# A change to a kernel

A Trainium2 kernel in raw Bass. Each change is traced through the code before it is run; then its result is given, and at the end why.

## The inputs

From the reference program:

~~~python
kernel_name = 'mk_hybrid_d4_jaxref_r8_8521d3'
~~~

The reference program's inputs, by name, type and shape:

~~~text
L0_attn_a_X: float32 [8, 512, 128]
L0_attn_a_Wq: float32 [128, 128]
L0_attn_a_Wv: float32 [128, 128]
L0_attn_a_q_norm_w: float32 [16, 8]
L0_attn_a_v_norm_w: float32 [16, 8]
L0_attn_b_Wq: float32 [128, 128]
L0_attn_b_Wk: float32 [128, 128]
L0_attn_b_Wv: float32 [128, 128]
L0_ffn_gate_w: float32 [8, 128]
L0_ffn_expert_bias: float32 [8]
L0_ffn_w_up: float32 [8, 512, 128]
L0_ffn_w_down: float32 [8, 128, 512]
L1_attn_a_Wqkv: float32 [128, 384]
L1_attn_a_bqkv: float32 [384]
L1_attn_a_Wout: float32 [128, 128]
L1_attn_a_bout: float32 [128]
L1_attn_b_Wk: float32 [128, 128]
L1_attn_b_Wq: float32 [128, 128]
L1_attn_b_Wv: float32 [128, 128]
L1_ffn_Wg: float32 [128, 8]
L1_ffn_bg: float32 [8]
L1_ffn_W1: float32 [8, 128, 512]
L1_ffn_b1: float32 [8, 512]
L1_ffn_W2: float32 [8, 512, 128]
L1_ffn_b2: float32 [8, 128]
L2_attn_a_Wq: float32 [128, 128]
L2_attn_a_bq: float32 [128]
L2_attn_a_Wk: float32 [128, 128]
L2_attn_a_bk: float32 [128]
L2_attn_a_Wv: float32 [128, 128]
L2_attn_a_bv: float32 [128]
L2_attn_a_Wo: float32 [128, 128]
L2_attn_a_bo: float32 [128]
L2_attn_b_w_qkv: float32 [128, 384]
L2_attn_b_w_proj: float32 [128, 128]
L2_attn_b_b_proj: float32 [128]
L2_attn_b_ln_gamma: float32 [128]
L2_attn_b_ln_beta: float32 [128]
L2_ffn_w_gate: float32 [352, 128]
L2_ffn_w_up: float32 [352, 128]
L2_ffn_w_down: float32 [128, 352]
L3_attn_a_qkv_w: float32 [384, 128]
L3_attn_a_qkv_b: float32 [384]
L3_attn_a_proj_w: float32 [128, 128]
L3_attn_a_proj_b: float32 [128]
L3_attn_b_w_norm_in: float32 [128]
L3_attn_b_w_norm_out: float32 [128]
L3_attn_b_router_w1: float32 [128, 64]
L3_attn_b_router_w2: float32 [64, 3]
L3_attn_b_router_b2: float32 [3]
L3_attn_b_ttt_w1: float32 [128, 32]
L3_attn_b_ttt_b1: float32 [32]
L3_attn_b_ttt_w2: float32 [32, 32]
L3_attn_b_ttt_b2: float32 [32]
L3_attn_b_lambdas: float32 [8]
L3_attn_b_slr_wq1: float32 [128, 32]
L3_attn_b_slr_wq2: float32 [128, 32]
L3_attn_b_slr_wk1: float32 [128, 32]
L3_attn_b_slr_wk2: float32 [128, 32]
L3_attn_b_slr_wv: float32 [128, 32]
L3_attn_b_slr_wo: float32 [32, 128]
L3_attn_b_slr_lam: float32 []
L3_attn_b_landmarks: float32 [64, 128]
L3_attn_b_mix_w: float32 [256, 128]
L3_attn_b_bus_compress: float32 [128, 128]
L3_attn_b_bus_expand: float32 [128, 128]
L3_attn_b_bus_publish: float32 [128, 128]
L3_ffn_w_gate: float32 [352, 128]
L3_ffn_w_up: float32 [352, 128]
L3_ffn_w_down: float32 [128, 352]
~~~

## The kernel

This version passes the check below. Parts that the changes do not touch are left out, as marked.

~~~python
import math
from contextlib import ExitStack
import numpy as np
import concourse.bass as bass
from concourse import mybir
FP32 = mybir.dt.float32
BF16 = mybir.dt.bfloat16
I32 = mybir.dt.int32
U32 = mybir.dt.uint32
ALU = mybir.AluOpType
ACT = mybir.ActivationFunctionType
AX = mybir.AxisListType
B, S, D = 8, 512, 128
P = 128
NT = B * S // P
TB = S // P
H, HD = 16, 8
# ... lines 18 to 32 left out
        self.sem, self.base, self.per = sem, PRIME, 0
    def begin(self, per):
        self.per = per
# ... lines 36 to 39 left out
    def upto(self, n):
        return self.base + n
# ... lines 42 to 46 left out
    def link(self, ins):
        self.k += 1
        ins.then_inc(self.s.sem, 1)
        self.eng.wait_ge(self.s.sem, self.s.at(self.i, self.k))
        if self.passed is not None:
            self.eng.sem_inc(self.passed, 1)
# ... lines 53 to 61 left out
    def sb(self, name, shape, dt=FP32):
        return self.ctx.enter_context(self.nc.sbuf_tensor(name, shape, dt))
# ... lines 64 to 75 left out
        self.sem, self.count = core.ctx.enter_context(core.nc.semaphore(name)), 0
# ... lines 77 to 104 left out
def load_stage(core, dram):
    nc = core.nc
    core.pool_passed = core.ctx.enter_context(nc.semaphore("pool_passed"))
    core.w = {}
    core.X = core.sb("X", [P, NT, D])
    core.XN = core.sb("XN", [P, NT, D])
    core.XNT = core.sb("XNT", [P, NT * P])
    core.identf = core.sb("identf", [P, P])
    core.identb = core.sb("identb", [P, P], BF16)
    core.mask_qk = core.sb("mask_qk", [P, P], BF16)
    core.mask_kq = core.sb("mask_kq", [P, P], BF16)
    core.half_ident = core.sb("half_ident", [P, 2, P], BF16)
    core.half_qk = core.sb("half_qk", [P, 2, P], BF16)
    core.ones_rows = core.sb("ones_rows", [24, S], BF16)
    core.pick_rows = core.sb("pick_rows", [3 * 32, B, P], BF16)
    core.keep_kq = core.sb("keep_kq", [P, P])
    core.ones = core.sb("ones", [P, P])
    core.iota8 = core.sb("iota8", [P, 8])
    core.minus_half = core.sb("minus_half", [P, 8])
    core.w_inT = core.sb("w_inT", [P, 2 * HID])
    core.w_outT = core.sb("w_outT", [P, 3, D])
    core.onesb = core.sb("onesb", [P, P], BF16)
    core.earlier = core.sb("earlier", [P, P], BF16)
    core.rank8 = core.sb("rank8", [P, 8])
    core.tri8 = core.sb("tri8", [P, 8, 8])
    core.iota_blocks = core.sb("iota_blocks", [P, ROUTED])
    core.zeros = core.sb("zeros", [P, D])
    core.rows_in = nc.dram_tensor("rows_in", [2 * ROUTED * P, D], FP32).ap()
    core.rows_out = nc.dram_tensor("rows_out", [2 * ROUTED * P, D], FP32).ap()
    core.cleared = Landed(core, "rows_cleared")
    core.clears = 4
    core.scattered = [Landed(core, f"scattered{h}") for h in range(2)]
    core.fetched = [Landed(core, f"fetched{k}") for k in range(3)]
    core.stored = [Landed(core, f"rows_stored{h}") for h in range(2)]
    core.gathered = [Landed(core, f"gathered{b}") for b in range(B)]
    core.room_up = core.sb("room_up", [P, 8, S])
    core.room_down = core.sb("room_down", [P, 8, TB, D])
    core.pieces_stored = [Landed(core, f"{n}_pieces_stored") for n in "qk"]
    core.stack_ready = [Landed(core, f"stack_ready{half}") for half in range(2)]
    core.max_placed = [Landed(core, f"max_placed{half}") for half in range(2)]
    core.ones_placed = Landed(core, "ones_placed")
    core.loads2 = core.ctx.enter_context(nc.semaphore("weights2_loaded"))
    core.work_base = None
    made = core.ctx.enter_context(nc.semaphore("constants_made"))
    done = core.ctx.enter_context(nc.semaphore("x_loaded"))
    core.loads = core.ctx.enter_context(nc.semaphore("weights_loaded"))
    core.dram, core.loads2_count = dram, 0
    dram_now = {name: src for name, src in dram.items() if name not in LATER}
    core.loads_pending = 16 * (len(dram_now) - 1)
    for name, src in dram_now.items():
        if name != "X":
            core.w[name] = core.sb(name, [P if n == 0 else x for n, x in enumerate(src.shape)])
    with nc.Block() as block:
        @block.sync
        def _(sp):
            sp.dma_start(core.X[:, :, :], token_view(dram["X"])).then_inc(done, 16)
            for name, src in dram_now.items():
                if name != "X":
                    dst = core.w[name][tuple(slice(0, x) for x in src.shape)]
                    sp.dma_start(dst, src).then_inc(core.loads, 16)
# ... lines 165 to 228 left out
def norm_stage(core, name):
    nc = core.nc
    with ExitStack() as ctx:
# ... lines 232 to 236 left out
        sig = core.begin(dve_step=1, stats_ready=1, rstd_ready=1, norm_ready=1, pool_norm_ready=1, normT_in_psum=1,
                         normT_ready=1)
        dve_step, stats_ready, rstd_ready, norm_ready, pool_norm_ready, normT_in_psum, normT_ready = sig
# ... lines 240 to 245 left out
        def normalise(eng, b, tiles):
            eng.wait_ge(rstd_ready.sem, rstd_ready.upto(b + 1))
# ... lines 248 to 252 left out
        def _(dve):
            ch = Chain(dve_step, dve, 0)
            for b in range(B + 1):
                u = b % 2
                if b < B:
# ... lines 258 to 265 left out
                    dve.tensor_scalar(var[:, u, :], mv[:, u, :, 1], LN_EPS, None, ALU.add).then_inc(stats_ready.sem, 1)
# ... lines 267 to 270 left out
        def _(pool):
            for b in range(B):
                u = b % 2
                pool.wait_ge(stats_ready.sem, stats_ready.upto(b + 1))
                if b >= 2:
                    pool.wait_ge(norm_ready.sem, norm_ready.upto(b - 1))
                pool.tensor_tensor(rstd[:, u, :], var[:, u, :], core.minus_half[:, 0:TB], ALU.pow).then_inc(rstd_ready.sem, 1)
# ... lines 278 to 290 left out
        def _(act):
            for b in range(B):
                act.wait_ge(normT_in_psum.sem, normT_in_psum.upto(b + 1))
                act.activation(core.XNT[:, b * S:(b + 1) * S], ps[:, b % 4, :], ACT.Copy).then_inc(normT_ready.sem, 1)
    for s in sig[1:]:
        s.per = B
    core.end(1, sig)
class RowNorm:
    def __init__(self, core, sb, banks):
        self.core, self.banks = core, banks
# ... lines 301 to 305 left out
        self.sig = core.begin(row_stats_ready=B, row_rstd_ready=B, row_bias_ready=B, row_norm_ready=B, rowT_in_psum=B, rowT_ready=B)
        self.stats_ready, self.rstd_ready, self.bias_ready, self.norm_ready, self.T_in_psum, self.T_ready = self.sig
    def statistics(self, dve, ch, b):
# ... lines 309 to 315 left out
        dve.tensor_scalar(self.var[:, tiles], self.mv[:, tiles, 1], LN_EPS, None, ALU.add).then_inc(self.stats_ready.sem, 1)
    def roots(self, pool, b):
        tiles = slice(b * TB, (b + 1) * TB)
        pool.wait_ge(self.stats_ready.sem, self.stats_ready.upto(b + 1))
        pool.tensor_tensor(self.rstd[:, tiles], self.var[:, tiles], self.core.minus_half[:, 0:TB], ALU.pow).then_inc(self.rstd_ready.sem, 1)
    def shifts(self, dve, b):
        tiles = slice(b * TB, (b + 1) * TB)
        dve.wait_ge(self.rstd_ready.sem, self.rstd_ready.upto(b + 1))
# ... lines 324 to 338 left out
    def read_transposes(self, act, b):
        act.wait_ge(self.T_in_psum.sem, self.T_in_psum.upto(b + 1))
        act.activation(self.core.XNT[:, b * S:(b + 1) * S], self.banks[b % len(self.banks)], ACT.Copy).then_inc(self.T_ready.sem, 1)
    def wait_T(self, eng, b):
        eng.wait_ge(self.T_ready.sem, self.T_ready.upto(b + 1))
    def end(self):
        self.core.end(1, self.sig)
# ... lines 346 to 350 left out
def heads_attention_stage(core, name, w, wo=None, bo=None, qk_bias=None, v_bias=None, rope=None, eps=0.0,
                          out_norm=None, grouped=False):
    nc = core.nc
    scale = 1.0 if grouped else 1.0 / math.sqrt(HD)
    causal = not grouped
# ... lines 356 to 359 left out
    NC = len(k_chunks)
    L = 2 * NC
    QUADS = 4
    STEPS = QUADS * L
    ALL = B * STEPS
    width = [sum(S - first_q[k] for k in c) for c in k_chunks]
    VW = HD + 1
# ... lines 367 to 370 left out
    with ExitStack() as ctx:
        def sb(n, shape, dt=FP32):
            return ctx.enter_context(nc.sbuf_tensor(f"{name}_{n}", shape, dt))
# ... lines 374 to 382 left out
        v1 = [x[:, :, 0:H * VW].rearrange("p t (h c) -> p t h c", c=VW) for x in v_row]
# ... lines 384 to 392 left out
        ao = [sb(f"ao{u}", [P, TB, D]) for u in range(2 if grouped else 1)]
        if projected:
            aoT = sb("aoT", [P, S])
        y = sb("y", [P, TB, D])
        if out_normed:
            stats = sb("stats", [P, TB, 6])
            mv = sb("mv", [P, TB, 2])
            var = sb("var", [P, TB])
# ... lines 401 to 406 stand in the diff
        ps_t = psum("ps_t", [P, 2, S])
        ps_v = psum("ps_v", [P, S])
        ps_x = psum("ps_x", [P, S])
        ps_xb = ps_x[:, :].bitcast(BF16)
# ... lines 411 to 420 stand in the diff
        if grouped:
            flat_stored = own.enter_context(nc.semaphore(f"{name}_flat_stored"))
            regrouped = [own.enter_context(nc.semaphore(f"{name}_{n}_regrouped")) for n in "qk"]
        block = ctx.enter_context(nc.Block())
        def steps():
            for T in range(-2 * STEPS, ALL + L + 3):
                yield T, T // STEPS, T // L % QUADS, T % L
        def named(table, T):
            return [n for n, at in table.items() if at == T + 2 * STEPS]
        counted = {n: n - 2 for n in range(2, B)} if grouped else {2: 0, 3: 1, 4: 2, 5: 7, 6: 8, 7: 9}
        rooted = {n: n - 1 for n in range(2, B)} if grouped else {2: 1, 3: 3, 4: 4, 5: 8, 6: 9, 7: 10}
        shifted = {n: n for n in range(2, B)} if grouped else {2: 1, 3: 7, 4: 8, 5: 9, 6: 10, 7: 11}
        normed = {n: L + 2 * n for n in range(2, B)} if grouped else {2: 5, 3: 9, 4: 25, 5: 27, 6: 29, 7: 31}
        split_at = 5 if grouped else 2
        def spare_uses(b, g, l):
            if g == 0:
# ... lines 437 to 443 left out
                if l == 3 and 0 <= b - 1 < B:
                    yield "back", QUADS * b - 1
# ... lines 446 to 456 left out
            if g > 0 and l == 3 and 0 <= b < B:
                yield "back", QUADS * b + g - 1
            if g == 3 and l == 1 and 0 <= b + 1 < B:
                yield "max", 2 * (b + 1)
        use = {}
        for T, b, g, l in steps():
            for what in spare_uses(b, g, l):
                use[what] = len(use)
        def in_spare(eng, what, n):
            eng.wait_ge(spare_ready.sem, spare_ready.upto(use[what, n] + 1))
# ... lines 467 to 469 left out
        def split(eng, ch, n, a, k):
            t0, t1 = turn[a][0][:, :], turn[a][1][:, :]
            p0, p1, p2 = [x[:, :] for x in piece[a]]
            whole = rope is not None or grouped
            if k == 0 and rope is not None:
                eng.wait_ge(spare_read.sem, spare_read.upto(use["qk"[a] + "_swapped", n] + 1))
                ch.link(eng.tensor_tensor(t0, t0, t1, ALU.add))
            if k == 1:
                if grouped:
                    eng.wait_ge(regrouped[a], 64 * (n + 1))
                elif rope is None:
                    eng.wait_ge(spare_read.sem, spare_read.upto(use["qk"[a], n] + 1))
# ... lines 482 to 494 left out
        def _(sp):
# ... lines 496 to 504 left out
            def place_stack(n, half):
                for a in range(2):
                    sp.wait_ge(pieces_stored[a].sem, pieces_stored[a].after(PLACES * (n + 1)))
                if n >= 2:
                    sp.wait_ge(scoresT_ready.sem, scoresT_ready.upto((n - 2) * STEPS + (2 * half + 2) * L))
# ... lines 510 to 513 left out
            def place_max(n):
                b, half = n // 2, n % 2
                sp.wait_ge(spare_read.sem, spare_read.upto(use["max", n] + 1))
# ... lines 517 to 519 left out
            def regroup(n, a):
                sp.wait_ge(spare_read.sem, spare_read.upto(use["qk"[a], n] + 1))
# ... lines 522 to 531 left out
            for T, b, g, l in steps():
                if g == 0 and l == 0 and 0 <= b + 1 < B:
                    place_stack(b + 1, 1)
                if grouped and g == 0 and 0 <= b + 2 < B and l in (1, 3):
                    regroup(b + 2, l // 2)
                if T == -2 * STEPS:
# ... lines 538 to 549 left out
        def _(pe):
# ... lines 551 to 567 left out
            def scores(n):
                b, g, l = n // STEPS, n // L % QUADS, n % L
# ... lines 570 to 586 left out
                                               core.half_qk[r, h, :], start=False, stop=(h == 1), skip_group_check=True)
                    off += keys[qt]
                mm.then_inc(scores_ready.sem, 1)
            def values(n):
                G, c = n // NC, n % NC
                b, g = G // QUADS, G % QUADS
                pe.wait_ge(probs_ready.sem, probs_ready.upto(2 * n + 2))
                if causal:
# ... lines 595 to 601 stand in the diff
                for kt in k_chunks[c]:
                    w_k = S - first_q[kt]
                    for a in range(4):
                        col = (4 * g + a) * VW
                        mm = pe.matmul(ps_v[32 * a:32 * a + 32, first_q[kt]:S], v_row[b % 2][:, kt, col:col + 32],
                                       e[:, a, off:off + w_k], start=(kt == 0), stop=(kt == TB - 1), skip_group_check=True)
                    off += w_k
                mm.then_inc(pv_ready.sem, 1)
            def spare(what, n):
                pe.wait_ge(spare_read.sem, spare_read.upto(use[what, n]))
                if what == "q":
                    rows.wait_T(pe, n)
                if what in ("q", "q_swapped", "k", "k_swapped"):
                    k = ("q", "q_swapped", "k", "k_swapped").index(what) if rope is not None else "qk".index(what)
                    mm = pe.matmul(ps_x[:, :], w[:, k * P:(k + 1) * P], core.XNT[:, n * S:(n + 1) * S], start=True, stop=True)
                elif what == "v":
                    k = 4 if rope is not None else 2
                    for t in range(TB):
                        mm = pe.matmul(ps_x[:, t * P:(t + 1) * P], core.XNT[:, n * S + t * P:n * S + (t + 1) * P],
                                       w[:, k * P:(k + 1) * P], start=True, stop=True)
                elif what == "max":
# ... lines 623 to 626 left out
                elif what == "back":
                    pe.wait_ge(pv_read.sem, pv_read.upto(n + 1))
                    for t in range(TB):
                        mm = pe.transpose(ps_x[:, t * P:(t + 1) * P], oT[:, t * P:(t + 1) * P], core.identf[:, :])
                elif what == "attnT":
                    for t in range(TB):
                        mm = pe.transpose(ps_x[:, t * P:(t + 1) * P], ao[0][:, t, :], core.identf[:, :])
                else:
                    for t in range(TB):
                        mm = pe.matmul(ps_x[:, t * P:(t + 1) * P], aoT[:, t * P:(t + 1) * P], wo[:, :], start=True, stop=True)
# ... lines 637 to 639 left out
            for T, b, g, l in steps():
                for n in named(normed, T):
                    rows.transposes(pe, n)
                if T == 0:
                    pe.wait_ge(v_zeroed.sem, v_zeroed.upto(2))
# ... lines 645 to 647 left out
                if T % 2 == 0 and 0 <= T + 3 * L < ALL:
                    scores(T + 3 * L)
                    scores(T + 3 * L + 1)
# ... lines 651 to 655 left out
        def _(act):
            def exponentials(T, b, g, l):
# ... lines 658 to 660 left out
                if n >= 3:
                    act.wait_ge(pv_ready.sem, pv_ready.upto(n - 2))
                act.activation(probs(n % 3, c, 0)[:, 2 * p:2 * p + 2, :], ps_t[:, :, 0:width[c]],
                               ACT.Exp, scale=scale).then_inc(probs_ready.sem, 1)
            def read_group(G):
                act.wait_ge(pv_ready.sem, pv_ready.upto(NC * (G + 1)))
                if G > 0:
                    in_spare(act, "back", G - 1)
                act.activation(oT[:, :], ps_v[:, :], ACT.Copy).then_inc(pv_read.sem, 1)
            def read_projection(what, n):
                a = "qk".index(what)
                in_spare(act, what, n)
                if grouped:
                    if n >= 1:
                        act.wait_ge(flat_stored, 16 * (2 * n - 1 + a))
                    act.activation(flat[a][:, :], ps_x[:, :], ACT.Copy).then_inc(spare_read.sem, 1)
                else:
# ... lines 678 to 689 stand in the diff
            for T, b, g, l in steps():
                for n in named(normed, T):
                    rows.normalise(act, n)
                    rows.read_transposes(act, n)
                if T == -STEPS:
                    act.wait_ge(v_zeroed.sem, v_zeroed.upto(2))
                if 0 <= T < ALL:
                    exponentials(T, b, g, l)
                if g == 0 and rope is None and 0 <= b + 2 < B and l in (0, 2):
                    read_projection("qk"[l // 2], b + 2)
                if g == 1 and l == 0 and projected and 0 <= b - 1 < B:
                    in_spare(act, "attnT", b - 1)
                    act.activation(aoT[:, :], ps_x[:, :], ACT.Copy).then_inc(spare_read.sem, 1)
                if g == 1 and l == 3 and 0 <= b < B or g == 3 and l == 2 and 0 <= b + 1 < B:
                    n = 2 * b + 1 if g == 1 else 2 * (b + 1)
                    in_spare(act, "max", n)
                    if n >= 1:
                        act.wait_ge(max_placed[(n - 1) % 2].sem, max_placed[(n - 1) % 2].after(2 * ((n - 1) // 2 + 1)))
                    act.activation(mT[:, :], ps_xb[0:24, 0:S], ACT.Copy).then_inc(spare_read.sem, 1)
                if l == 2 and 0 <= QUADS * b + g - 1 < QUADS * B:
                    read_group(QUADS * b + g - 1)
# ... lines 711 to 723 stand in the diff
            rows.roots(pool, 1)
            for u in range(2):
                pool.memset(v_row[u][:, :, :], 1.0).then_inc(v_zeroed.sem, 1)
            ch = Chain(pool_step, pool, 0)
            def keep(T, b, g, l):
                c, p = l // 2, l % 2
                pool.wait_ge(probs_ready.sem, probs_ready.upto(T + 1))
                e = probs(T // 2 % 3, c, 0)[:, 2 * p:2 * p + 2, :]
                off = 0
                for kt in k_chunks[c]:
                    here = e[:, :, off:off + P]
                    kept = pool.affine_select(out=here, in_=here, compare_op=ALU.is_ge, fill=0.0, base=0,
# ... lines 736 to 741 stand in the diff
                x = core.XN[:, n * TB:(n + 1) * TB, :]
                pool.tensor_tensor(x, x, over_tokens(bo[:, :]), ALU.add).then_inc(bias_added.sem, 1)
            def finish_output(n):
                x = (core.XN if grouped else core.X)[:, n * TB:(n + 1) * TB, :]
                if out_normed or grouped:
                    pool.wait_ge(out_ready.sem, out_ready.upto(n + 1))
                else:
                    pool.wait_ge(spare_read.sem, spare_read.upto(use["out", n] + 1))
# ... lines 750 to 752 left out
                pool.tensor_tensor(x, x, y[:, :, :], ALU.add).then_inc(out_read.sem, 1)
            for T, b, g, l in steps():
                for n in named(rooted, T):
                    rows.roots(pool, n)
                if T == split_at - 2 * STEPS:
                    for k in range(6):
                        split(pool, ch, 0, 0, k)
                if causal and 0 <= T < ALL:
                    keep(T, b, g, l)
# ... lines 762 to 767 stand in the diff
                if g == 3 and l == 0 and out_normed and 0 <= b < B:
                    add_bias(b)
                if g == 3 and l == 3 and 0 <= b - 1 < B:
                    finish_output(b - 1)
            if out_normed:
                pool.wait_ge(stats_ready.sem, stats_ready.upto(B))
                pool.tensor_tensor(rstd[:, :], var[:, :], core.minus_half[:, 0:TB], ALU.pow).then_inc(rstd_ready.sem, 1)
            finish_output(B - 1)
            pool_step.per = ch.k
        @block.vector
        def _(dve):
            ch = Chain(dve_step, dve, 0)
            def maxima(n):
                b, g, l = n // STEPS, n // L % QUADS, n % L
# ... lines 782 to 788 left out
            def split_maxima(n):
                b, half = n // 2, n % 2
                dve.wait_ge(scores_read.sem, scores_read.upto(b * STEPS + (2 * half + 2) * L))
                if n >= 1:
                    in_spare(dve, "max", n - 1)
                src = negm[:, :, :, 4 * half:4 * half + 4]
                for k in range(3):
                    place = m_piece[:, :, :, k, :]
                    e = dve.tensor_copy(place, src)
# ... lines 798 to 802 left out
                    ch.link(dve.tensor_tensor(dst, src, place, ALU.subtract))
                    src = dst
            def rotate(what, n):
# ... lines 806 to 809 left out
                dve.scalar_tensor_tensor(turn[a][k][:, :], ps_x[:, :], qk_bias[:, 2 * a + k:2 * a + k + 1], rope[:, k, :],
                                         ALU.add, ALU.mult).then_inc(spare_read.sem, 1)
            def subtract_first(what, n):
# ... lines 813 to 816 left out
                dve.tensor_tensor(turn[a][1][:, :], ps_x[:, :], piece[a][0][:, :], ALU.subtract).then_inc(spare_read.sem, 1)
            def weighted(G):
                in_spare(dve, "back", G)
                pv = ps_x[:, :].rearrange("p (t h c) -> p t h c", t=TB, c=32)
# ... lines 821 to 826 left out
                c = G % QUADS * 32
                if projected and c == 0 and G > 0:
                    in_spare(dve, "attnT", G // QUADS - 1)
                dve.tensor_tensor(ao[G // QUADS % len(ao)][:, :, c:c + 32].rearrange("p t (h d) -> p t h d", d=HD),
                                  pv[:, :, :, 0:HD], r, ALU.mult).then_inc(spare_read.sem, 1)
            def ungroup(n, k):
                i, j = k // 4, k % 4
                if k == 0:
                    dve.wait_ge(spare_read.sem, spare_read.upto(use["back", QUADS * n + 3] + 1))
                    if n >= 1:
                        dve.wait_ge(out_read.sem, out_read.upto(n))
                src = ao[n % 2][:, :, :].rearrange("p k (t i d) -> p t k i d", t=4, i=4)[32 * j:32 * j + 32, :, :, i, :]
                dst = y[:, :, :].rearrange("p t (k j d) -> p t k j d", k=4, j=4)[32 * i:32 * i + 32, :, :, j, :]
                e = dve.tensor_copy(dst, src)
                if k == len(UNGROUP_AT) - 1:
                    e.then_inc(out_ready.sem, 1)
            def add_output(n):
                in_spare(dve, "out", n)
                po = ps_x[:, :].rearrange("p (t d) -> p t d", t=TB)
                if n >= 1:
                    dve.wait_ge(out_read.sem, out_read.upto(n))
                if not out_normed:
                    dve.tensor_tensor(y[:, :, :], po, bo[:, :].rearrange("p (a d) -> p a d", a=1).broadcast_to([P, TB, D]),
                                      ALU.add).then_inc(spare_read.sem, 1)
                    return
                dve.wait_ge(bias_added.sem, bias_added.upto(n + 1))
                dve.tensor_tensor(y[:, :, :], core.XN[:, n * TB:(n + 1) * TB, :], po, ALU.add).then_inc(spare_read.sem, 1)
                dve.wait_ge(spare_read.sem, spare_read.upto(use["out", n] + 1))
# ... lines 855 to 860 left out
                dve.tensor_scalar(var[:, :], mv[:, :, 1], LN_EPS, None, ALU.add).then_inc(stats_ready.sem, 1)
            def normalise(n):
                dve.wait_ge(rstd_ready.sem, rstd_ready.upto(n + 1))
                for t in range(TB):
                    e = dve.tensor_scalar(y[:, t, :], y[:, t, :], mv[:, t, 0:1], rstd[:, t:t + 1], ALU.subtract, ALU.mult)
                e.then_inc(out_ready.sem, 1)
# ... lines 867 to 870 left out
            for T, b, g, l in steps():
                if l == 4 and 0 <= QUADS * b + g - 1 < QUADS * B:
                    weighted(QUADS * b + g - 1)
                if g == 1 and l == 2 and projected and 0 <= b - 1 < B:
                    add_output(b - 1)
                if 0 <= T + 3 * L < ALL:
                    maxima(T + 3 * L)
                if g == 0 and 0 <= b + 2 < B:
                    if rope is not None and l in (0, 1, 2, 5):
                        rotate({0: "q", 1: "q_swapped", 2: "k", 5: "k_swapped"}[l], b + 2)
                    if rope is None and not grouped and l in (0, 2):
                        subtract_first("qk"[l // 2], b + 2)
                if T == -2 * STEPS + L:
# ... lines 884 to 889 left out
                if grouped and 0 <= b - 1 < B and g * L + l in UNGROUP_AT:
                    ungroup(b - 1, UNGROUP_AT.index(g * L + l))
                if g == 0 and l == L - 1 and 0 <= b < B:
                    split_maxima(2 * b + 1)
                if g == 1 and l == 5 and v_bias is not None and 0 <= b + 1 < B:
                    n = b + 1
                    in_spare(dve, "v", n)
                    if n >= 2:
                        dve.wait_ge(pv_ready.sem, pv_ready.upto((n - 1) * QUADS * NC))
                    dve.tensor_tensor(v1[n % 2][:, :, :, 0:HD], ps_x[:, :].rearrange("p (t h d) -> p t h d", t=TB, d=HD),
                                      v_bias[:, :].rearrange("p (a h d) -> p a h d", a=1, d=HD).broadcast_to([P, TB, H, HD]),
                                      ALU.add).then_inc(spare_read.sem, 1)
                if g == 2 and l == L - 1 and 0 <= b + 1 < B:
# ... lines 903 to 905 left out
            if grouped:
                for k, at in enumerate(UNGROUP_AT):
                    if at >= L + 3:
# ... lines 909 to 911 left out
            dve_step.per = ch.k
    spare_ready.per = spare_read.per = len(use)
    scores_ready.per = scores_read.per = scoresT_ready.per = probs_ready.per = ALL
    probs_kept.per = ALL * causal
    max_ready.per = 2 * B
    q_pieces_ready.per = k_pieces_ready.per = B
    first_piece.per = 2 * B * (rope is None and not grouped)
    pv_ready.per, pv_read.per = B * QUADS * NC, B * QUADS
    bias_added.per = B * out_normed
# ... lines 921 to 926 stand in the diff
        stack_ready[a].end(4 * B)
        max_placed[a].end(2 * B)
    ones_placed.end(4)
    rows.end()
def batch_norm_stage(core, name):
    nc = core.nc
    with ExitStack() as ctx:
        def sb(n, shape, dt=FP32):
            return ctx.enter_context(nc.sbuf_tensor(f"{name}_{n}", shape, dt))
        stats = sb("stats", [P, B, TB, 6])
        mv = sb("mv", [P, B, 2])
        both = sb("both", [P, 2, B])
# ... lines 939 to 946 left out
        sig = core.begin(dve_step=1, stats_ready=1, out_ready=1, sum_ready=1, rstd_ready=1, row_bias_ready=1, norm_ready=B)
        dve_step, stats_ready, out_ready, sum_ready, rstd_ready, shift_ready, norm_ready = sig
# ... lines 949 to 953 left out
        def _(dve):
            ch = Chain(dve_step, dve, 0)
# ... lines 956 to 965 left out
            dve.tensor_tensor(both[:, 1, :], sq[:, :], mv[:, :, 1], ALU.add).then_inc(stats_ready.sem, 1)
            dve.wait_ge(out_ready.sem, out_ready.upto(1))
# ... lines 968 to 971 left out
            dve.wait_ge(rstd_ready.sem, rstd_ready.upto(1))
# ... lines 973 to 977 left out
            dve_step.per = ch.k
        @block.gpsimd
        def _(pool):
            pool.wait_ge(sum_ready.sem, sum_ready.upto(1))
            pool.tensor_tensor(rstd[:, :], var[:, :], core.minus_half[:, 0:1].broadcast_to([P, B]), ALU.pow).then_inc(rstd_ready.sem, 1)
        @block.tensor
        def _(pe):
            pe.wait_ge(made, 1)
            pe.wait_ge(stats_ready.sem, stats_ready.upto(1))
            pe.matmul(ps[:, :, :].rearrange("p a b -> p (a b)"), average[:, :], both[:, :, :].rearrange("p a b -> p (a b)"),
                      start=True, stop=True).then_inc(out_ready.sem, 1)
# ... lines 989 to 995 left out
def single_head_attention_stage(core, name, w):
    nc = core.nc
    scale = 1.0 / math.sqrt(D)
    with ExitStack() as ctx:
        def sb(n, shape, dt=FP32):
            return ctx.enter_context(nc.sbuf_tensor(f"{name}_{n}", shape, dt))
# ... lines 1002 to 1016 left out
        sig = core.begin(dve_step=1, qT_in_psum=B + 1, qT_ready=B + 1, tokens_in_psum=B, v_ready=B, scores_ready=B * TB,
# ... lines 1018 to 1026 left out
        def _(pe):
# ... lines 1028 to 1031 left out
            def values(b):
                if b >= 1:
                    pe.wait_ge(v_ready.sem, v_ready.upto(b))
# ... lines 1035 to 1056 left out
            def attend(b, qt):
                pe.wait_ge(probsT_ready.sem, probsT_ready.upto(b * TB + qt + 1))
                if qt == 0:
                    pe.wait_ge(v_ready.sem, v_ready.upto(b + 1))
                    if b >= 1:
                        pe.wait_ge(out_read.sem, out_read.upto(b))
# ... lines 1063 to 1065 left out
                if qt == TB - 1:
                    mm.then_inc(out_ready.sem, 1)
# ... lines 1068 to 1083 left out
        def _(act):
            def exponentials(b, qt):
# ... lines 1086 to 1089 left out
                if b >= 3 and qt == 0:
                    act.wait_ge(out_read.sem, out_read.upto(b - 2))
# ... lines 1092 to 1094 left out
            act.activation(wqk[:, :], ps_q[:, 0:D], ACT.Copy, scale=scale).then_inc(qT_ready.sem, 1)
            for i, qt in steps():
# ... lines 1097 to 1100 left out
                if 0 <= i + 1 < B and qt == 2:
# ... lines 1102 to 1104 left out
                    act.activation(qT[(i + 1) % 2][:, :], ps_q[:, :], ACT.Copy).then_inc(qT_ready.sem, 1)
                if 0 <= i + 1 < B and qt == 3:
                    act.wait_ge(v_in_psum.sem, v_in_psum.upto(i + 2))
                    if i >= 2:
                        act.wait_ge(out_ready.sem, out_ready.upto(i - 1))
                    act.activation(v[(i + 1) % 3][:, :, :], ps_v[:, :].rearrange("p (t d) -> p t d", t=TB), ACT.Copy).then_inc(v_ready.sem, 1)
# ... lines 1111 to 1113 left out
        def _(pool):
            for i in range(-2, B + 2):
                if 0 <= i + 2 < B:
                    rows.roots(pool, i + 2)
                if 0 <= i - 2 < B:
                    b = i - 2
                    pool.wait_ge(out_read.sem, out_read.upto(b + 1))
# ... lines 1121 to 1123 left out
        def _(dve):
# ... lines 1125 to 1130 left out
            def read_probs(b, qt):
                n = P * (qt + 1)
                dve.wait_ge(probsT_in_psum.sem, probsT_in_psum.upto(b * TB + qt + 1))
                if b >= 2:
                    dve.wait_ge(out_ready.sem, out_ready.upto(b - 1))
                dve.tensor_copy(ET[b % 2][:, qt, 0:n], ps_e[(b * TB + qt) % 2][:, 0:n]).then_inc(probsT_ready.sem, 1)
            def divide(b):
                ch.link(dve.reciprocal(rec[:, b % 2, :], total[:, b % 3, :]))
                dve.wait_ge(out_ready.sem, out_ready.upto(b + 1))
# ... lines 1140 to 1142 left out
                dve.tensor_tensor(y[b % 2][:, :, :], ps_o[:, :].rearrange("p (t d) -> p t d", t=TB), r, ALU.mult).then_inc(out_read.sem, 1)
# ... lines 1144 to 1158 left out
def linear_attention_stage(core, name, w, masks, v_scale):
    nc = core.nc
    ROWS, WAVES = 4, 4
    ALL = B * WAVES
    with ExitStack() as ctx:
        def sb(n, shape, dt=FP32):
            return ctx.enter_context(nc.sbuf_tensor(f"{name}_{n}", shape, dt))
# ... lines 1166 to 1181 left out
        ps_x = psum("ps_x", [P, S])
        ps_o = psum("ps_o", [P, S])
        ps_s = psum("ps_s", [P, ROWS, S])
        sig = core.begin(dve_step=1, v_zeroed=1, tokens_in_psum=1, squares_ready=1, sums_ready=1, roots_ready=1, v_ready=1,
# ... lines 1186 to 1196 left out
        def _(pe):
            def tokens(b):
                if b >= 1:
                    pe.wait_ge(v_ready.sem, v_ready.upto(b))
# ... lines 1201 to 1203 left out
            def queries(b):
                if b >= 1:
                    pe.wait_ge(state_ready.sem, state_ready.upto(b))
                if b >= 2:
                    pe.wait_ge(out_ready.sem, out_ready.upto(b - 1))
                pe.matmul(ps_x[:, :], w[:, 0:D], core.XNT[:, b * S:(b + 1) * S], start=True, stop=True).then_inc(qT_in_psum.sem, 1)
            def states(b):
                pe.wait_ge(qT_ready.sem, qT_ready.upto(b + 1))
                pe.wait_ge(v_ready.sem, v_ready.upto(b + 1))
# ... lines 1213 to 1236 left out
            def values(W):
# ... lines 1238 to 1247 left out
                mm.then_inc(pv_ready.sem, 1)
            def back(b):
# ... lines 1250 to 1252 left out
                else:
                    pe.wait_ge(out_ready.sem, out_ready.upto(b))
# ... lines 1255 to 1285 left out
        def _(act):
# ... lines 1287 to 1294 left out
            def read_queries(b):
                act.wait_ge(qT_in_psum.sem, qT_in_psum.upto(b + 1))
                act.activation(qT[b % 2][:, :], ps_x[:, :], ACT.Copy).then_inc(qT_ready.sem, 1)
            def copy_scores(W):
                act.wait_ge(scores_ready.sem, scores_ready.upto(W + 1))
                if W >= 2:
                    act.wait_ge(pv_ready.sem, pv_ready.upto(W - 1))
                act.activation(A[W % 2][:, 2:4, :], ps_s[:, 2:4, :], ACT.Copy).then_inc(scores_copied.sem, 1)
            def read_output(b):
                act.wait_ge(pv_ready.sem, pv_ready.upto((b + 1) * WAVES))
                act.activation(oT[:, :], ps_o[:, :], ACT.Copy, scale=v_scale).then_inc(oT_ready.sem, 1)
# ... lines 1306 to 1323 left out
        def _(pool):
            for u in range(2):
                pool.memset(v[u][:, :, :], 0.0).then_inc(v_zeroed.sem, 1)
# ... lines 1327 to 1336 left out
            def add(b):
                x = core.X[:, b * TB:(b + 1) * TB, :]
                pool.wait_ge(out_ready.sem, out_ready.upto(b + 1))
# ... lines 1340 to 1354 left out
        def _(dve):
# ... lines 1356 to 1367 left out
            def scale_v(b):
                for t in range(TB):
                    src = ps_p[:, t, D:2 * D].rearrange("p (c n e) -> p n c e", c=ROWS, n=WAVES)
                    r = rstd[b % 2][:, t, H:2 * H].rearrange("p (c n a) -> p n c a", c=ROWS, a=1).broadcast_to([P, WAVES, ROWS, HD])
                    e = dve.tensor_tensor(v_heads(b % 2, t), src, r, ALU.mult)
                e.then_inc(v_ready.sem, 1)
# ... lines 1374 to 1378 left out
            def keep(W):
                dve.wait_ge(scores_ready.sem, scores_ready.upto(W + 1))
                if W >= 2:
                    dve.wait_ge(pv_ready.sem, pv_ready.upto(W - 1))
# ... lines 1383 to 1386 left out
            def scale_output(b):
# ... lines 1388 to 1391 left out
                dve.tensor_tensor(y[:, :, :].rearrange("p t (h e) -> p t h e", e=HD),
                                  ps_x[:, :].rearrange("p (t h e) -> p t h e", t=TB, e=HD), r, ALU.mult).then_inc(out_ready.sem, 1)
            sums(0)
            newton(0)
            dve.wait_ge(v_zeroed.sem, v_zeroed.upto(2))
# ... lines 1397 to 1416 left out
    v_zeroed.per = 2
    kT_ready.per = scores_ready.per = scores_copied.per = upper_kept.per = lower_kept.per = pv_ready.per = ALL
    for s in (tokens_in_psum, squares_ready, sums_ready, roots_ready, v_ready, qT_in_psum, qT_ready, state_in_psum, state_ready,
              oT_ready, back_in_psum, out_ready, out_added):
        s.per = B
    core.end(1, sig)
def batch_attention_stage(core, name, w, bias, wo, bo):
    nc = core.nc
    scale = HD ** -0.5
    TURNS, HALF = TB, B // 2
# ... lines 1427 to 1429 left out
    with ExitStack() as ctx:
        def sb(n, shape, dt=FP32):
            return ctx.enter_context(nc.sbuf_tensor(f"{name}_{n}", shape, dt))
# ... lines 1433 to 1460 left out
        sig = core.begin(dve_step=1, pool_step=1, stats_ready=TURNS, rstd_ready=TURNS, shifted_ready=TURNS, norm_ready=TURNS,
# ... lines 1462 to 1493 left out
        def _(pe):
# ... lines 1495 to 1518 left out
            def value_sums(i):
# ... lines 1520 to 1531 left out
                mm.then_inc(pv_ready.sem, 1)
# ... lines 1533 to 1541 left out
            def out_products(i):
                for n in range(2):
                    pe.wait_ge(attnT_ready.sem, attnT_ready.upto(2 * i + n + 1))
                    if i >= 1:
                        pe.wait_ge(out_read.sem, out_read.upto(2 * (i - 1) + n + 1))
# ... lines 1547 to 1550 left out
                    mm.then_inc(out_ready.sem, 1)
# ... lines 1552 to 1562 left out
        def _(act):
# ... lines 1564 to 1569 left out
            def read_tokens(i):
                if i >= 2:
                    act.wait_ge(proj_in_psum.sem, proj_in_psum.upto(B * (i - 1)))
                for n in range(2):
                    act.wait_ge(xT_in_psum.sem, xT_in_psum.upto(2 * i + n + 1))
                    act.activation(xT[i % 2][:, HALF * n:HALF * (n + 1), :], ps_t[n][:, :, :], ACT.Copy).then_inc(xT_ready.sem, 1)
            def read_projections(i):
                if i >= 2:
                    act.wait_ge(weighted_ready.sem, weighted_ready.upto(B * (i - 1)))
                for b in range(B):
                    act.wait_ge(proj_in_psum.sem, proj_in_psum.upto(B * i + b + 1))
                    act.activation(qkv[i % 2][:, b, :], ps_p[b % 2][:, :], ACT.Copy).then_inc(proj_read.sem, 1)
# ... lines 1582 to 1585 left out
            def read_att(i):
                if i >= 1:
                    act.wait_ge(out_ready.sem, out_ready.upto(2 * i))
                for n in range(2):
                    act.wait_ge(attnT_in_psum.sem, attnT_in_psum.upto(2 * i + n + 1))
                    act.activation(attT[:, HALF * n:HALF * (n + 1), :], ps_t[n][:, :, :], ACT.Copy).then_inc(attnT_ready.sem, 1)
            act.activation(turned_w[:, :, 2 * D:3 * D], w[:, 2 * D:3 * D].rearrange("p (a n) -> p a n", a=1).broadcast_to([P, B, D]),
                           ACT.Copy).then_inc(weight_ready.sem, 1)
# ... lines 1594 to 1613 left out
        def _(pool):
            ch = Chain(pool_step, pool, 0)
            def roots(i):
                pool.wait_ge(stats_ready.sem, stats_ready.upto(i + 1))
                pool.tensor_tensor(rstd[:, i, :], var[:, i, :], core.minus_half[:, 0:B], ALU.pow).then_inc(rstd_ready.sem, 1)
            def bias_pieces():
                src = bias[0:B, 0:2 * D].rearrange("p (h d) -> p h d", d=HD)
# ... lines 1621 to 1645 left out
        def _(dve):
            ch = Chain(dve_step, dve, 0)
            def statistics(i):
# ... lines 1649 to 1654 left out
                dve.tensor_scalar(var[:, i, :], mv[:, i, :, 1], LN_EPS, None, ALU.add).then_inc(stats_ready.sem, 1)
            def shifts(i):
                dve.wait_ge(rstd_ready.sem, rstd_ready.upto(i + 1))
# ... lines 1658 to 1677 left out
            def weighted(i):
                dve.wait_ge(probs_ready.sem, probs_ready.upto(i + 1))
                if i >= 1:
                    dve.wait_ge(pv_ready.sem, pv_ready.upto(i))
# ... lines 1682 to 1687 left out
            def divided(i):
                dve.wait_ge(pv_ready.sem, pv_ready.upto(i + 1))
# ... lines 1690 to 1695 left out
            def add_output(i):
                for n in range(2):
                    dve.wait_ge(out_ready.sem, out_ready.upto(2 * i + n + 1))
                    x = turn_of(core.X, i)[:, HALF * n:HALF * (n + 1), :]
                    dve.tensor_tensor(x, x, ps_o[n][:, :, :], ALU.add).then_inc(out_read.sem, 1)
            src = w[:, 0:2 * D].rearrange("p (a h d) -> p a h d", a=1, d=HD).broadcast_to([P, B, 2 * H, HD])
# ... lines 1702 to 1709 left out
            turned(dve, 3, src, out, room, cos, sin).then_inc(weight_ready.sem, 1)
# ... lines 1711 to 1730 left out
def mixer_stage(core, name, w, meanT):
# ... lines 1732 to 1736 left out
    with ExitStack() as ctx:
        def sb(n, shape, dt=FP32):
            return ctx.enter_context(nc.sbuf_tensor(f"{name}_{n}", shape, dt))
# ... lines 1740 to 1782 left out
        ps_x = psum("ps_x", [P, S])
        ps_o = psum("ps_o", [P, TB, D])
        sig = core.begin(dve_step=1, pool_step=1, stats_ready=1, rstd_ready=1, norm_ready=1, pool_norm_ready=1, normT_in_psum=1,
# ... lines 1786 to 1800 left out
        def _(pe):
# ... lines 1802 to 1847 left out
            def slr(b):
                pe.wait_ge(context_ready.sem, context_ready.upto(b + 1))
                pe.matmul(ps_x[:, :], w["l3b_wo"][:, :], ctxT[:, :], start=True, stop=True).then_inc(slr_in_psum.sem, 1)
# ... lines 1851 to 1872 left out
            def route_logits():
                pe.wait_ge(silu_ready.sem, silu_ready.upto(1))
                pe.matmul(ps_x[0:B, 0:NR], hidden[:, :], w["l3b_r2"][0:SLOTS, :], start=True, stop=True).then_inc(route_in_psum.sem, 1)
# ... lines 1876 to 1879 left out
            def route_arc():
                pe.wait_ge(landT_ready.sem, landT_ready.upto(1))
                pe.matmul(ps_x[:, 0:B], w["l3b_land"][0:SLOTS, :], landT[:, :], start=True, stop=True).then_inc(route_in_psum.sem, 1)
# ... lines 1883 to 1913 left out
        def _(act):
# ... lines 1915 to 1918 left out
            def read_projections(b):
# ... lines 1920 to 1922 left out
                act.activation(v[:, b, :, :], ps_e[:, b % 2, :, 0:DH], ACT.Copy).then_inc(qkv_ready.sem, 1)
# ... lines 1924 to 2149 left out
        s.per = B
    for s in (scores_ready, max_ready, probs_ready, ratio_ready, diag_ready, attn_ready, attnT_in_psum, attnT_ready):
        s.per = ALL
    route_in_psum.per = 4
    core.end(1, sig)
def bus_stage(core, name, w, meanT):
    nc = core.nc
    with ExitStack() as ctx:
        def sb(n, shape, dt=FP32):
            return ctx.enter_context(nc.sbuf_tensor(f"{name}_{n}", shape, dt))
# ... lines 2160 to 2163 left out
        ps_p = ctx.enter_context(nc.psum_tensor(f"{name}_ps_p", [P, B], FP32))
# ... lines 2165 to 2189 left out
def routed_experts_stage(core, name, w, bias, up, down, top2=False, b1=None, b2=None):
    nc = core.nc
    NE, NC = 8, 4
# ... lines 2193 to 2199 left out
    with ExitStack() as ctx:
        def sb(n, shape, dt=FP32):
            return ctx.enter_context(nc.sbuf_tensor(f"{name}_{n}", shape, dt))
# ... lines 2203 to 2208 left out
        both = sb("both", [P, NT, NE], BF16)
# ... lines 2210 to 2217 left out
        upto = sb("upto", [P, HALVES, NE, NE])
# ... lines 2219 to 2249 left out
        sig = core.begin(dve_step=1, proj_in_psum=1, shifted_ready=1, exp_ready=1, chosen_ready=1, counts_in_psum=1, slots_ready=1,
                         owners_ready=1, b1_ready=1, xT_in_psum=1, xT_ready=1, up_ready=1, act_ready=1, down_ready=1, down_read=1,
                         stats_ready=1, roots_ready=1, own_up_ready=1)
# ... lines 2253 to 2562 left out
    shifted_ready.per = exp_ready.per = int(top2)
    b1_ready.per = int(b1 is not None)
    xT_in_psum.per = xT_ready.per = down_read.per = ALL
    own_up_ready.per = up_ready.per = act_ready.per = down_ready.per = ALL * GROUP
    stats_ready.per = roots_ready.per = B * top2
# ... lines 2568 to 2576 left out
def expert_weights_stage(core, layer):
    with core.nc.Block() as block:
        @block.sync
        def _(sp):
            for name, room in ((f"{layer}_up", core.room_up), (f"{layer}_down", core.room_down)):
                core.w[name] = room
                src = core.dram[name]
# ... lines 2584 to 2601 left out
    ch.link(dve.tensor_reduce(scale, x, AX.X, ALU.max, apply_absolute_value=True))
# ... lines 2603 to 2611 left out
def quantized_weights_stage(core, name, w_in, w_out):
# ... lines 2613 to 2615 left out
    with ExitStack() as ctx:
        def sb(n, shape, dt=FP32):
            return ctx.enter_context(nc.sbuf_tensor(f"{name}_{n}", shape, dt))
# ... lines 2619 to 2626 left out
        sig = core.begin(dve_step=32, quant_ready=2, quantT_in_psum=1)
        dve_step, quant_ready, quantT_in_psum = sig
# ... lines 2629 to 2654 left out
def quantized_ffn_stage(core, name):
# ... lines 2656 to 2660 left out
    W = T2 * P
    MAGIC = 0.75 * 2.0 ** 23
    with ExitStack() as ctx:
        def sb(n, shape, dt=FP32):
            return ctx.enter_context(nc.sbuf_tensor(f"{name}_{n}", shape, dt))
# ... lines 2666 to 2682 left out
        ps_x = psum("ps_x", [P, W])
# ... lines 2684 to 2686 left out
        sig = core.begin(dve_step=1, pool_step=1, x_inv_ready=1, xq_ready=1, xqT_in_psum=1, xT_ready=1, up_ready=1,
# ... lines 2688 to 2834 left out
    x_inv_ready.per = B
    for s in (xq_ready, xqT_in_psum, xT_ready, quant_ready, out_ready, out_read):
        s.per = ALL
    for s in (up_ready, act_ready, mul_done, quantT_in_psum, quantT_ready):
        s.per = 2 * ALL
# ... lines 2840 to 2852 left out
        core = Core(nc, ctx)
# ... lines 2854 to 2932 left out
    ch = np.arange(D)
# ... lines 2934 to 2982 left out
def kernel(**inputs):
# ... lines 2984 to 2987 left out
    for name, x in lay_out({k: np.asarray(v) for k, v in inputs.items()}).items():
        arrays[f"in_{name}"] = x
        dram[name] = nc.dram_tensor(f"in_{name}", x.shape, FP32, kind="ExternalInput").ap()
# ... lines 2991 to 2994 left out
~~~

## The check

Each version is built for the chip and then run in the instruction-level simulator with its race detector on. The run must end, and the outputs must be finite and agree with the reference within bounds. A version can fail by a data race, a semaphore race, a deadlock, NaN or inf, wrong values, a read of memory that it has not written, or a refusal by the build. The simulator fills memory that was never written with NaN and refuses most reads of bytes that still belong to an earlier tile.

## Change 1, to the kernel above

~~~diff
--- before.py
+++ after.py
@@ -401,6 +401,7 @@
             rstd = sb("rstd", [P, TB])
         if grouped:
             flat = [sb(f"{n}_flat", [P, S]) for n in "qk"]
+            v_flat = sb("v_flat", [P, S])
             scratch = nc.dram_tensor(f"{name}_scratch", [2, H, HD * 16, 32], FP32).ap()
         stack = nc.dram_tensor(f"{name}_stack", [2, BLOCKS, 4, HD, 4, S], BF16).ap()
         ps_s = [psum(f"ps_s{n}", [P, 2, S]) for n in range(2)]
@@ -411,10 +412,10 @@
         rows = RowNorm(core, sb, [ps_t[:, u, :] for u in range(2)])
         sig = core.begin(spare_ready=1, spare_read=1, first_piece=1, q_pieces_ready=1, k_pieces_ready=1, scores_ready=1, scores_read=1,
                          max_ready=1, scoresT_ready=1, probs_ready=1, probs_kept=1, pv_ready=1, pv_read=1,
-                         bias_added=1, stats_ready=1, rstd_ready=1, out_ready=1, out_read=1, dve_step=1, pool_step=1, v_zeroed=2)
+                         bias_added=1, stats_ready=1, rstd_ready=1, out_ready=1, out_read=1, dve_step=1, pool_step=1, v_zeroed=2, v_ready=B)
         (spare_ready, spare_read, first_piece, q_pieces_ready, k_pieces_ready, scores_ready, scores_read, max_ready, scoresT_ready,
          probs_ready, probs_kept, pv_ready, pv_read, bias_added, stats_ready, rstd_ready, out_ready, out_read,
-         dve_step, pool_step, v_zeroed) = sig
+         dve_step, pool_step, v_zeroed, v_ready) = sig
         pieces_ready = (q_pieces_ready, k_pieces_ready)
         own = core.ctx
         pieces_stored, stack_ready, max_placed, ones_placed = core.pieces_stored, core.stack_ready, core.max_placed, core.ones_placed
@@ -595,7 +596,9 @@
                     pe.wait_ge(probs_kept.sem, probs_kept.upto(2 * n + 2))
                 if c == 0:
                     pe.wait_ge(pv_read.sem, pv_read.upto(G))
-                    if g == 0:
+                    if g == 0 and grouped:
+                        pe.wait_ge(v_ready.sem, v_ready.upto(b + 1))
+                    elif g == 0:
                         pe.wait_ge(spare_read.sem, spare_read.upto(use["v", b] + 1))
                 e = probs(n % 3, c, 0)
                 off = 0
@@ -678,12 +681,6 @@
                     if n >= 1:
                         act.wait_ge(pieces_stored[a].sem, pieces_stored[a].after(PLACES * n))
                     act.activation(piece[a][0][:, :], ps_x[:, :], ACT.Copy).then_inc(first_piece.sem, 1)
-            def read_grouped_values(n, j):
-                for i in range(4):
-                    src = ps_x[32 * i:32 * i + 32, :].rearrange("p (t k j d) -> p k t j d", t=4, k=4, j=4)[:, :, :, j, :]
-                    a = act.activation(v1[n % 2][32 * j:32 * j + 32, :, i::4, 0:HD], src, ACT.Copy)
-                if j == 3:
-                    a.then_inc(spare_read.sem, 1)
             for n in range(2):
                 rows.normalise(act, n)
                 rows.read_transposes(act, n)
@@ -711,13 +708,15 @@
                 if g == 1 and l == 5 and v_bias is None and 0 <= b + 1 < B:
                     n = b + 1
                     in_spare(act, "v", n)
-                    if n >= 2:
-                        act.wait_ge(pv_ready.sem, pv_ready.upto((n - 1) * QUADS * NC))
-                    if not grouped:
+                    if grouped:
+                        if n >= 1:
+                            act.wait_ge(v_ready.sem, v_ready.upto(n))
+                        act.activation(v_flat[:, :], ps_x[:, :], ACT.Copy).then_inc(spare_read.sem, 1)
+                    else:
+                        if n >= 2:
+                            act.wait_ge(pv_ready.sem, pv_ready.upto((n - 1) * QUADS * NC))
                         act.activation(v1[n % 2][:, :, :, 0:HD], ps_x[:, :].rearrange("p (t h d) -> p t h d", t=TB, d=HD),
                                        ACT.Copy).then_inc(spare_read.sem, 1)
-                if grouped and 0 <= b + 1 < B and 0 <= g * L + l - (L + 5) < 4:
-                    read_grouped_values(b + 1, g * L + l - (L + 5))
         @block.gpsimd
         def _(pool):
             rows.roots(pool, 0)
@@ -736,6 +735,19 @@
                                               pattern=[[0, 2], [1, P]], channel_multiplier=-1)
                     off += S - first_q[kt]
                 kept.then_inc(probs_kept.sem, 1)
+            def group_values(n, k):
+                i, j = k // 4, k % 4
+                if k == 0:
+                    pool.wait_ge(spare_read.sem, spare_read.upto(use["v", n] + 1))
+                    if n >= 2:
+                        pool.wait_ge(pv_ready.sem, pv_ready.upto((n - 1) * QUADS * NC))
+                src = v_flat[32 * i:32 * i + 32, :].rearrange("p (t k j d) -> p k t j d", t=4, k=4, j=4)[:, :, :, j, :]
+                e = pool.tensor_copy(v1[n % 2][32 * j:32 * j + 32, :, i::4, 0:HD], src)
+                if k == 15:
+                    e.then_inc(v_ready.sem, 1)
+                    pool.wait_ge(v_ready.sem, v_ready.upto(n + 1))
+                else:
+                    ch.link(e)
             def over_tokens(x):
                 return x.rearrange("p (a d) -> p a d", a=1).broadcast_to([P, TB, D])
             def add_bias(n):
@@ -762,6 +774,9 @@
                 k = T % STEPS - 5
                 if 0 <= k < 12 and 1 <= b + 2 < B:
                     split(pool, ch, b + 2, k // 6, k % 6)
+                if grouped and 0 <= b + 1 < B and 0 <= T % STEPS - (2 * L + 1) < 8:
+                    for k in range(2):
+                        group_values(b + 1, 2 * (T % STEPS - (2 * L + 1)) + k)
                 if g == 2 and l == 3 and out_normed and 0 <= b - 1 < B:
                     pool.wait_ge(stats_ready.sem, stats_ready.upto(b))
                     pool.tensor_tensor(rstd[:, :], var[:, :], core.minus_half[:, 0:TB], ALU.pow).then_inc(rstd_ready.sem, 1)
@@ -921,6 +936,7 @@
     stats_ready.per = rstd_ready.per = B * out_normed
     out_ready.per = B * (out_normed or grouped)
     out_read.per = B
+    v_ready.per = B * grouped
     core.end(1, sig)
     for a in range(2):
         pieces_stored[a].end(PLACES * B)
~~~

### Trace

1. The hunks, in order.
- Hunk 1: new SBUF tensor `v_flat` [P, S] fp32, grouped only.
- Hunk 2: new signal `v_ready=B` in `core.begin`, unpacked last.
- Hunk 3: PE `values`, grouped and g == 0, waits on `v_ready.upto(b + 1)` instead of `spare_read`.
- Hunk 4: `read_grouped_values` (16 ACT copies `ps_x` to `v1`) removed.
- Hunk 5: ACT copies `ps_x` to `v_flat` in one instruction, waits on `v_ready.upto(n)`, increments `spare_read`; the `pv_ready` wait stays only for the non-grouped branch.
- Hunk 6: new Pool `group_values(n, k)`: 16 copies `v_flat` to `v1[n % 2]`, linked by `ch`, the last incrementing `v_ready`.
- Hunk 7: calls to it, two per step over 8 steps.
- Hunk 8: `v_ready.per = B * grouped`.

2. Constants. The lines defining `k_chunks` are left out. The passing code uses `l == 5` and `L = 2 * NC`, so L ≥ 6. With TB = 4 key tiles, NC is 3 or 4, and L is 6 or 8. Both values are carried below.

3. The signal. `begin` lists 22 names and the tuple has 22, `v_ready` last in both. Does the name collide with `RowNorm`'s signals, which are open at the same time? Those are `row_*` and `rowT_*`, so no. `v_ready` is already a keyword of `core.begin` in `single_head_attention_stage` and `linear_attention_stage`. For non-grouped calls nothing increments or waits on it, and `per` becomes `B * False` = 0, which replaces the initial B before `core.end(1, sig)`. For grouped calls n = 0..7 give 8 increments, equal to `per` = 8.

4. Operand legality and data. The Pool copy reads `v_flat` and writes `v1`, both SBUF. The Trainium skill, "GPSIMD Engine Reference", states that this engine has no PSUM access; the PSUM read stays on ACT, which has one. Source shape after `[:, :, :, j, :]` is [32, k=4, t=4, d=8], since 512 = 4·4·4·8. The destination `[32j:32j+32, :, i::4, 0:HD]` is [32, TB=4, 4 heads, 8]. The index map is the removed one with `ps_x` replaced by its full fp32 copy. k = 0..15 gives every (i, j): k=0 is (0,0), k=6 is (1,2), k=15 is (3,3). All 128 partitions and 16 heads are covered. Column HD of each head keeps the memset's 1.0. The copy moves from quadrant i to quadrant j on Pool. The same page ties each core to its own 16 partitions for ordinary compute; the Trainium skill does not say whether a copy with different start partitions is refused. This stays an open risk. The dtype of `v_row` is in left-out lines.

5. Schedule. ACT copies value n = b + 1 at `g == 1 and l == 5`, offset L + 5 in the batch: 11 for L = 6, 13 for L = 8. Pool runs offsets 2L+1 to 2L+8: 13..20 of 24, or 17..24 of 32. All eight steps fit inside STEPS. `T % STEPS` is non-negative in Python for b = -1, so n = 0 runs at T = -STEPS + 2L + 1. The tail b = 8 fails `b + 1 < B`, as does b = 7, so n ends at 7.

6. `v_flat`, write then read. ACT's copy carries `.then_inc(spare_read.sem, 1)`, one increment for the "v" use as before. Pool at k == 0 waits for `spare_read.upto(use["v", n] + 1)`. Can another increment meet that value? PE's `spare` waits `spare_read.upto(use[what, n])` before each use, so use m+1 is not produced before read m has incremented; the count rises in use order. Later k follow the wait in Pool's program. Read after write is closed.

7. `v_flat`, read then overwrite. For n ≥ 1 ACT waits `v_ready.upto(n)`: n = 1 needs 1, n = 4 needs 4, n = 7 needs 7. That increment sits on k = 15 of n − 1. Copies k = 0..14 each pass through `ch.link`, which increments and waits for completion before the next issues, so all 16 reads have finished. Pool did this work one batch earlier, and no cycle forms.

8. `v1[n % 2]`, PE read then Pool overwrite. The removed ACT wait `pv_ready.upto((n - 1) * QUADS * NC)` reappears on Pool at k == 0. With NC = 3: n = 2 needs 12, all value products of batch 0, the previous reader of slot 0; n = 7 needs 72, batch 5, slot 1. Pool runs this in batch n − 1, after batch n − 2's products, which need only `v_ready.upto(n - 1)`, already raised earlier in Pool's program.

9. `v1`, Pool write then PE read. `values` waits `v_ready.upto(b + 1)` at c == 0, g == 0; later groups follow in PE's program. PE reads 32 columns from `col`, including neighbouring heads, all written either by the 16 copies or by the memset. Batch 0 needs 1, batch 7 needs 8.

10. Memset against the new copies, same engine. `pool.memset(v_row[u], 1.0).then_inc(v_zeroed.sem, 1)` writes the bytes the copies overwrite. Formerly ACT waited on `v_zeroed` at `T == -STEPS`. Pool has no direct `v_zeroed` wait. Is the write after write ordered? ACT still waits `v_zeroed.upto(2)` at T = -STEPS, then at T = -STEPS + L + 5 issues the `v_flat` copy for n = 0, whose `spare_read` increment Pool awaits at k == 0. The chain memsets → `v_zeroed` → ACT copy → `spare_read` → Pool copy orders both slots through semaphores.

11. Pool neighbours and chain count. Consecutive copies write the same partitions at disjoint heads or other partitions, and are linked regardless. k = 15 is not linked but is followed by `pool.wait_ge(v_ready.sem, v_ready.upto(n + 1))`, so later Pool work starts after it completes. The chain gains 15 × 8 = 120 links, absorbed by `pool_step.per = ch.k`. Each copy has exactly one increment. `split` runs at offsets 5..16 and touches `turn` and `piece`, not `v1`.

12. `ps_x` bank. ACT's read follows `in_spare(act, "v", n)`, and PE's next use waits on its increment. The read now ends at offset L + 5 instead of L + 8, which releases the bank earlier but only after the single full read completes.

13. Deadlock. Pool at offset 2L + 1 blocks on ACT's offset L + 5 copy. ACT up to that point needs Pool work from earlier steps (`roots`, pieces) and `v_ready.upto(n)` from the previous batch. PE's spare for "v" depends on earlier uses only. ACT and PE never wait, before offset L + 5, on Pool work placed after offset 2L + 1 of the same batch in the printed lines; `finish_output` at g == 3 is awaited by `ungroup` a batch later.

14. Space. `v_flat` adds 2048 bytes per partition in the grouped stage; the total cannot be formed from the printed lines.

15. Weighing. No fault was found in the printed lines. The riskiest ordered access is Pool's first write into `v1` after its own memset and after PE's reads, closed by `pool.wait_ge(spare_read.sem, spare_read.upto(use["v", n] + 1))` with ACT's `v_zeroed` wait, and by the `pv_ready` wait. Remaining risks are a refusal of the cross-quadrant Pool copy or of the extra space. The forecast is a pass.

Verdict before the run: it passes the check (chance of passing: 77 in 100).

### Result

The version passed the check. It also gave the right result on a Trainium2 chip.

## Why change 1 passed

A near version failed with a data race:

~~~text
RaceCondition: Serialization hazard (Pool instruction with Q7 core 2 writing SBUF partitions 32-47 then Pool instruction with Q7 core 0 writing SBUF partitions 32-47): the earlier instruction is Pool instruction #300 and engine Pool is only synchronized with Pool instructions through #299 when the current instruction issues; two Q7 cores both reading, or both writing, the same 16 SBUF partitions at the same time can corrupt data and hang the Pool engine (seen on trn2 hardware). Make the Pool engine wait for the earlier instruction's completion before it issues the current one.
Earlier instruction:
[cut]
~~~

From that version to this one:

~~~diff
--- before.py
+++ after.py
@@ -746,4 +746,7 @@
                 if k == 15:
                     e.then_inc(v_ready.sem, 1)
+                    pool.wait_ge(v_ready.sem, v_ready.upto(n + 1))
+                else:
+                    ch.link(e)
             def over_tokens(x):
                 return x.rearrange("p (a d) -> p a d", a=1).broadcast_to([P, TB, D])
~~~

The weak place is the Pool queue. `group_values` copies from partitions `32 * i` to `32 * j`.

The deciding rule comes from the message: two cores must not both write, or both read, the same 16 partitions at once. It is stated by partition, not by byte. The Trainium skill, "GPSIMD Engine Reference", says that consecutive Pool instructions are no barrier between cores.

The message does not name the pair. The later instruction is likely k = 1 (source 0-31, destination 32-63). The earlier one, #300, is likely an ordinary full-partition Pool instruction before the copies, possibly from `split`, whose lines are partly left out. On trn2 this has been seen to corrupt data and hang the engine, as the message says; the near version was not run on a chip.

In the near version no Pool completion wait stood after k = 0. Here `ch.link(e)` waits for each of k = 0..14 to complete, which likely covers #300 as well. `pool.wait_ge(v_ready.sem, v_ready.upto(n + 1))` does the same after k = 15; either line alone was not run.

In the earlier kernel ACT did these copies, so no Q7 core moved these values across quadrants. The chip run gave the right result.

The trace in hindsight. The forecast was right, with the main risk misranked. Step 11 decided it by noting the links and the k = 15 wait, but called them incidental ("linked regardless"). Of its "the same partitions at disjoint heads or other partitions", only the second case occurs between consecutive copies: j = k % 4 changes every copy, so only copies a multiple of 4 apart share a destination. It dismissed `split` by tensor, while the message's rule goes by partition. Step 15 named the memset and PE ordering as riskiest, not the cross-core overlap.

Step 2 left NC at 3 or 4 and step 5 carried both, but step 8 counted for NC = 3 alone; with NC = 4, its 12 and 72 become 16 and 96. The result settles the doubts on the cross-quadrant copy (step 4) and space (step 14). Step 4's tie of each core to its own fixed 16 partitions is false: the cores are counted from the operand's start partition, so core k handles partitions start+16k to start+16k+15.

To carry over. When a change adds Pool copies whose source and destination start in different quadrants, check that a completion wait on Pool separates each copy from the Pool instructions before and after it, even where the tensors or bytes are disjoint.
